# A change to a kernel

A Trainium2 kernel in raw Bass. Each change is traced through the code before it is run; then its result is given, and at the end why.

## The inputs

From the reference program:

~~~python
kernel_name = 'mk_prb_d2_jaxref_r8_19a2d9'
~~~

The reference program's inputs, by name, type and shape:

~~~text
L0_attn_x: float32 [8, 512, 128]
L0_attn_w_in: float32 [384, 128]
L0_attn_b_in: float32 [384]
L0_attn_w_out: float32 [128, 128]
L0_attn_b_out: float32 [128]
L0_ffn_weight_q: int8 [128, 128]
L0_ffn_weight_scale: float32 [128]
L0_ffn_bias: float32 [128]
L1_attn_Wk: float32 [128, 128]
L1_attn_bk: float32 [128]
L1_attn_Wq: float32 [128, 128]
L1_attn_bq: float32 [128]
L1_attn_Wv: float32 [128, 128]
L1_attn_bv: float32 [128]
L1_ffn_norm_scale: float32 [128]
L1_ffn_w_router: float32 [8, 128]
L1_ffn_w_up: float32 [8, 512, 128]
L1_ffn_w_down: float32 [8, 128, 256]
~~~

## The kernel

This version passes the check below. Parts that the changes do not touch are left out, as marked.

~~~python
from contextlib import ExitStack
import concourse.bass as bass
from concourse import mybir
F32 = mybir.dt.float32
BF16 = mybir.dt.bfloat16
I32 = mybir.dt.int32
U32 = mybir.dt.uint32
ALU = mybir.AluOpType
ACT = mybir.ActivationFunctionType
AX = mybir.AxisListType
P = 128
NB = 8
T = 512
NT = T // P
# ... lines 15 to 17 left out
HP = P // 2
NS = T // HP
HG = 4
STEPS = NA // HG
# ... lines 22 to 32 left out
NA_BANKS = 3
RING = 3
# ... lines 35 to 42 left out
def layer0(nc, ctx, x, w_inT, b_in, bv, w_outT, b_out, wqT, wscale, fbias, x1_dram, buf, later):
    parts_dram = nc.dram_tensor("parts_dram", [NB, 2, 2, NTERM, HP, T], BF16).ap()
    base_dram = nc.dram_tensor("base_dram", [NB, P, NT, P], F32).ap()
    def sb(name, shape, dt=F32):
        return ctx.enter_context(nc.sbuf_tensor(name, shape, dt))
    def sem(name):
        return ctx.enter_context(nc.semaphore(name))
# ... lines 50 to 52 left out
    wq = sb("wq", [P, P], BF16)
# ... lines 54 to 61 left out
    ident = buf["ident"]
# ... lines 63 to 84 left out
    xnT = [sb(f"xnT{i}", [P, T]) for i in range(2)]
# ... lines 86 to 99 left out
    x1s, dma_x1 = buf["x1s"], buf["x1_stored"]
    A = [ctx.enter_context(nc.psum_tensor(f"A{i}", [P, 512], F32)) for i in range(NA_BANKS)]
    SB = [ctx.enter_context(nc.psum_tensor(f"SB{i}", [P, 512], F32)) for i in range(NB_BANKS)]
    PV = ctx.enter_context(nc.psum_tensor("PV", [P, 512], F32))
    misc = ctx.enter_context(nc.psum_tensor("misc", [P, 512], F32))
# ... lines 105 to 108 left out
    dve_const dve_bn dve_ag dve_amax dve_xs dve_xr dve_ffn dve_max dve_mp dve_bv dve_rec dve_ctx dve_x1
    act_bq act_xnT act_xqT act_qf act_q1 act_kf act_k1 act_exp act_v act_pv act_mT act_ctxT
    pe_xnT pe_q pe_k pe_xqT pe_ffn pe_v pe_A pe_B pe_PV pe_mT pe_ctx pe_ctxT pe_out pe_bv""".split()
    s = {n: sem(n) for n in names}
    (dma_w, dma_rows, dma_x, dma_base_r, dma_base_w, dma_pq, dma_pk, dma_stack, dma_m, dma_later, pool_later,
     pool_const, dve_fill, pool_rs, pool_ve, pool_xn, pool_t1, pool_t2, pool_xq, pool_b0, pool_b1, pool_b2,
     pool_rq, pool_q2, pool_q3, pool_rk, pool_k2, pool_k3,
     dve_const, dve_bn, dve_ag, dve_amax, dve_xs, dve_xr, dve_ffn, dve_max, dve_mp, dve_bv, dve_rec, dve_ctx, dve_x1,
     act_bq, act_xnT, act_xqT, act_qf, act_q1, act_kf, act_k1, act_exp, act_v, act_pv, act_mT, act_ctxT,
     pe_xnT, pe_q, pe_k, pe_xqT, pe_ffn, pe_v, pe_A, pe_B, pe_PV, pe_mT, pe_ctx, pe_ctxT, pe_out, pe_bv) = (
# ... lines 119 to 124 left out
    block = ctx.enter_context(nc.Block())
    @block.sync
    def _(sp):
# ... lines 128 to 133 left out
        def store_parts(g, which):
            tile, runs, done, ready = ((qp, QRUNS, dma_pq, pool_q3), (kp, KRUNS, dma_pk, pool_k3))[which]
            sp.wait_ge(ready, g + 1)
            for par in range(2):
                for n, count, part, width in runs:
                    src = tile[HP * par:HP * par + HP, part:part + width, :]
                    if width < count:
                        src = src.to_broadcast([HP, count, T])
                    sp.dma_start(parts_dram[g, which, par, n:n + count].rearrange("n r t -> r n t"), src)\
                        .then_inc(done, 16)
        def load(g):
            pg = g % RING
            if g >= RING:
                sp.wait_ge(pe_B, SLOTS * (g - RING + 1))
            for which, tile, stored in ((0, Qs, dma_pq), (1, Ks, dma_pk)):
                sp.wait_ge(stored, PARTS * (g + 1))
                for par in range(2):
                    r0 = HP * par
                    sp.dma_start(tile[pg][r0:r0 + MROW].rearrange("r a t -> r (a t)"),
                                 parts_dram[g, which, par].rearrange("n (d a) t -> (n d) (a t)", a=NA))\
                        .then_inc(dma_stack, 16)
        def place_max(step):
            hg, pg = step % STEPS, step // STEPS % RING
# ... lines 157 to 159 left out
            for par in range(2):
                r0 = HP * par + MROW
                sp.dma_start(Qs[pg][r0:r0 + 2, HG * hg:HG * hg + HG, :].rearrange("r a (s q) -> r (a s) q", q=HP),
# ... lines 163 to 170 left out
        for row, src in ((ws_row, wscale), (bo_row, b_out), (fb_row, fbias)):
            sp.dma_start(row[:], src.partition_broadcast(P)).then_inc(dma_rows, 16)
# ... lines 173 to 193 left out
            place_max(STEPS * b + 1)
            if b > 0:
                sp.wait_ge(dve_x1, b)
                sp.dma_start(x1v[b - 1], x1s[:]).then_inc(dma_x1, 16)
            if g + 1 < NB:
                load_x(g + 1)
            if g < NB:
                store_parts(g, 0)
                store_parts(g, 1)
            if b + 1 < NB:
                place_max(STEPS * b + 2)
            if g < NB:
                load(g)
                sp.wait_ge(pool_b2, g + 1)
                sp.dma_start(base_dram[g], base2[:]).then_inc(dma_base_w, 16)
        sp.wait_ge(dma_x1, 16 * 2)
# ... lines 210 to 216 stand in the diff
        sp.wait_ge(dve_x1, NB)
        sp.dma_start(x1v[NB - 1], x1s[:]).then_inc(dma_x1, 16)
        sp.wait_ge(dma_later, 16 * (2 + len(later)))
    @block.gpsimd
    def _(pool):
        pool.memset(ident[:], 0.0).then_inc(pool_const, 1)
        pool.memset(mhalf[:], -0.5).then_inc(pool_const, 1)
        pool.memset(ident16[:], 0.0).then_inc(pool_const, 1)
        pool.memset(band[:], 0.0).then_inc(pool_const, 1)
        pool.wait_ge(pool_const, 4)
        for m in (ident, ident16):
            pool.affine_select(out=m[:], in_=m[:], compare_op=ALU.not_equal, fill=1.0, base=0,
                               pattern=[[-1, P]], channel_multiplier=1).then_inc(pool_const, 1)
        for half in range(2):
            pool.wait_ge(pool_const, 6 + 2 * half)
            near = band[HP * half:HP * half + HP, 0:HP]
# ... lines 233 to 238 left out
        def rstd_of(g):
            pool.wait_ge(dve_ag, NT * (g + 1))
            pool.tensor_scalar(veps[:], mv[:, :, 1], 1e-5, None, ALU.add).then_inc(pool_ve, 1)
            pool.wait_ge(pool_ve, g + 1)
            pool.tensor_tensor(rstd[:], veps[:], mhalf[:], ALU.pow).then_inc(pool_rs, 1)
        def norm(g):
            pool.wait_ge(pool_rs, g + 1)
            if g > 0:
                pool.wait_ge(pe_xnT, g)
# ... lines 248 to 250 left out
            for i in range(NT):
                pool.tensor_scalar(xn[:, i, :], xb[:, i, :], mv[:, i, 0:1], rstd[:, i:i + 1],
                                   ALU.subtract, ALU.mult).then_inc(pool_xn, 1)
        def base_x(g):
# ... lines 255 to 257 left out
            pool.tensor_tensor(base0[:], xb[:], xn[:], ALU.add).then_inc(pool_b0, 1)
        def quant_scale(g):
# ... lines 260 to 262 left out
            for i in range(NT):
                pool.tensor_scalar(t1[:, i, :], xn[:, i, :], xrec[:, i:i + 1], MAGIC, ALU.mult, ALU.add)\
# ... lines 265 to 275 left out
        def base_bias(g):
# ... lines 277 to 279 left out
            pool.tensor_tensor(base1[:], base0[:], bsum_row[:].unsqueeze(1).to_broadcast([P, NT, P]), ALU.add)\
                .then_inc(pool_b1, 1)
        def base_ffn(g):
# ... lines 283 to 286 left out
            pool.tensor_tensor(base2[:], base1[:], ffn[:], ALU.add).then_inc(pool_b2, 1)
# ... lines 288 to 313 left out
        pool.wait_ge(dve_const, 2)
# ... lines 315 to 339 left out
        for dst, value in ((buf["tri"], 1.0), (buf["ones"], 1.0), (buf["mhalf"], -0.5)):
            pool.memset(dst[:], value).then_inc(pool_later, 1)
        pool.wait_ge(pool_later, 3)
        pool.affine_select(out=buf["tri"][:], in_=buf["tri"][:], compare_op=ALU.is_gt, fill=0.0, base=0,
                           pattern=[[1, P]], channel_multiplier=-1).then_inc(pool_later, 1)
    @block.scalar
    def _(act):
        act.wait_ge(dma_w, 32)
        SC = float(HD) ** -0.5
        act.activation(bq_col[:], b_col[:, 0:1], ACT.Copy, scale=SC).then_inc(act_bq, 1)
        def evac_xnT(g):
            act.wait_ge(pe_xnT, g + 1)
            act.activation(xnT[g % 2][:], misc[:], ACT.Copy).then_inc(act_xnT, 1)
        def evac_q(g):
            act.wait_ge(pe_q, g + 1)
# ... lines 355 to 363 left out
        def evac_k(g):
            act.wait_ge(pe_k, g + 1)
# ... lines 366 to 372 left out
        def evac_xqT(g):
            act.wait_ge(pe_xqT, g + 1)
            act.activation(xqT[:], misc16, ACT.Copy).then_inc(act_xqT, 1)
        def evac_mT(step):
# ... lines 377 to 379 left out
            act.activation(mT[:, step % 2, :], misc16[0:2 * UNITS, 0:P], ACT.Copy).then_inc(act_mT, 1)
# ... lines 381 to 388 left out
        def evac_pv(step):
# ... lines 390 to 392 left out
            act.activation(cs[:, step % STEPS, :], PV[:], ACT.Copy).then_inc(act_pv, 1)
        def evac_v(g, odd, par):
            act.wait_ge(pe_v, g + 1)
            if g < 2:
                act.wait_ge(dve_const, 8)
# ... lines 398 to 403 left out
            act.activation(out, vals[rows, :, par], ACT.Copy).then_inc(act_v, 1)
        def evac_ctxT(g):
            act.wait_ge(pe_ctxT, g + 1)
            act.activation(ctxT[:], misc[:], ACT.Copy).then_inc(act_ctxT, 1)
# ... lines 408 to 451 left out
    def _(dve):
# ... lines 453 to 462 left out
        def scales(g):
# ... lines 464 to 466 left out
            nc.vector.tensor_scalar(xscale[:], amax[:], 1e-6, 1.0 / 127.0, ALU.max, ALU.mult).then_inc(dve_xs, 1)
            dve.wait_ge(dve_xs, g + 1)
            nc.vector.reciprocal(xrec[:], xscale[:]).then_inc(dve_xr, 1)
        def ffn_out(g, i):
# ... lines 471 to 475 left out
            nc.vector.scalar_tensor_tensor(ffn[:, i, :], misc[:, i * P:(i + 1) * P], xscale[:, i:i + 1],
                                           ws_row[:], ALU.mult, ALU.mult).then_inc(dve_ffn, 1)
        def maxima(step, n):
# ... lines 479 to 484 left out
            nc.vector.tensor_tensor_reduce(scores_of, scores_of, band[:, skip:skip + w], -1.0, 3e38, ALU.add, ALU.min,
                                           mneg[:, step % 2, col:col + 1]).then_inc(dve_max, 1)
        def max_parts(step):
# ... lines 488 to 492 left out
            nc.vector.tensor_reduce(upper, mneg[:, par, :].unsqueeze(2), AX.X, ALU.max).then_inc(dve_mp, 1)
            dve.wait_ge(dve_mp, 2 * step + 1)
            nc.vector.tensor_tensor(lower, mneg[:, par, :], upper, ALU.subtract).then_inc(dve_mp, 1)
        def context(g, half, bank):
# ... lines 497 to 503 left out
            nc.vector.tensor_tensor(ctxn[:, 2 * half:2 * half + 2, :].rearrange("p q (h d) -> p (q h) d", d=HD),
                                    v[:, :, 0:HD], rec[:, half, :].unsqueeze(2).to_broadcast([P, 2 * H, HD]),
                                    ALU.mult).then_inc(dve_ctx, 1)
        def out_x1(g):
            dve.wait_ge(pe_out, g + 1)
# ... lines 509 to 511 left out
            nc.vector.tensor_tensor(x1s[:].rearrange("p i d -> p (i d)"), misc[:],
                                    base_r[:].rearrange("p i d -> p (i d)"), ALU.add).then_inc(dve_x1, 1)
# ... lines 514 to 523 left out
        nc.vector.tensor_copy(wq[:], wq8[:].bitcast(mybir.dt.int8)).then_inc(dve_const, 1)
        nc.vector.tensor_copy(bv_wide[:], bv_col[:].to_broadcast([P, P])).then_inc(dve_bv, 1)
        nc.vector.tensor_tensor(fb_row[:], bo_row[:], fb_row[:], ALU.add).then_inc(dve_bv, 1)
        dve.wait_ge(dve_bv, 2)
        dve.wait_ge(pe_bv, 1)
        nc.vector.tensor_tensor(bsum_row[:], PV[:, 0:P], fb_row[:], ALU.add).then_inc(dve_const, 1)
        dve.wait_ge(pool_const, 10)
        nc.vector.tensor_copy(ends16[:, 0, :], band[:, 0:HP]).then_inc(dve_const, 1)
        nc.vector.tensor_copy(ends16[:, 1, :], band[:, 4 * HP:5 * HP]).then_inc(dve_const, 1)
# ... lines 533 to 537 left out
        for i in range(2):
            nc.vector.memset(Va[i][:], 0.0).then_inc(dve_const, 1)
        dve.wait_ge(dve_const, 6)
        for par in range(2):
            rows, col = slice(HP * par, HP * par + HP), 2 * HD * par + HD
            for i in range(2):
                nc.vector.memset(Va[i][rows, :, :, col:col + 1], 1.0).then_inc(dve_const, 1)
# ... lines 545 to 587 left out
    def _(pe):
        def turn_xn(g, before):
            pe.wait_ge(pool_xn, NT * (g + 1))
            pe.wait_ge(*before)
            for i in range(NT):
                mm = nc.tensor.transpose(misc[:, i * P:(i + 1) * P], xn[:, i, :], ident[:])
            mm.then_inc(pe_xnT, 1)
        def project(g, which, done, before):
            pe.wait_ge(act_xnT, g + 1)
            pe.wait_ge(*before)
            nc.tensor.matmul(misc[:], w_in[:, which * P:(which + 1) * P], xnT[g % 2][:], start=True, stop=True)\
                .then_inc(done, 1)
        def values(g, before):
            pe.wait_ge(act_xnT, g + 1)
            pe.wait_ge(*before)
            for i in range(NT):
                mm = nc.tensor.matmul(misc[:, i * P:(i + 1) * P], xnT[g % 2][:, i * P:(i + 1) * P],
                                      w_in[:, 2 * P:3 * P], start=True, stop=True)
            mm.then_inc(pe_v, 1)
        def turn_xq(g, before):
            pe.wait_ge(pool_xq, g + 1)
            pe.wait_ge(*before)
            for i in range(NT):
                mm = nc.tensor.transpose(misc16[:, i * P:(i + 1) * P], xq[:, i, :], ident16[:])
            mm.then_inc(pe_xqT, 1)
        def ffn_mm(g, before):
            pe.wait_ge(act_xqT, g + 1)
            pe.wait_ge(*before)
            for i in range(NT):
                mm = nc.tensor.matmul(misc[:, i * P:(i + 1) * P], xqT[:, i * P:(i + 1) * P], wq[:],
                                      start=True, stop=True)
            mm.then_inc(pe_ffn, 1)
        def piece(step, n):
# ... lines 621 to 628 left out
            for r0 in (0, HP):
                rows = slice(r0, r0 + MROW)
                mm = nc.tensor.matmul(A[k % NA_BANKS][r0:r0 + HP, 0:w], Qs[b % RING][rows, a, HP * sub:HP * sub + HP],
                                      Ks[b % RING][rows, a, lo:lo + w], start=True, stop=True)
            mm.then_inc(pe_A, 1)
# ... lines 634 to 637 left out
        def scores(b, u):
# ... lines 639 to 651 left out
            for r0 in (0, HP):
# ... lines 653 to 658 left out
                mm = nc.tensor.matmul(ends, ident16[rows, rows], masks, start=False, stop=True, skip_group_check=True)
            mm.then_inc(pe_B, 1)
        def attend(step, sub):
# ... lines 662 to 667 left out
            for c in range(HG):
                mm = nc.tensor.matmul(PV[32 * c:32 * c + 32, lo:lo + w], Va[b % 2][:, sub, HG * hg + c, :],
                                      Pb[:, group % 4, c, 0:w], start=sub == 0, stop=True, skip_group_check=True,
                                      tile_position=(0, 32 * c))
            mm.then_inc(pe_PV, 1)
        def turn_ctx(g, half, bank, before):
            pe.wait_ge(act_pv, STEPS * (g + 1))
            pe.wait_ge(*before)
            for q in range(2):
                for hg in range(STEPS):
                    k, qb = 2 * q + hg, 2 * half + q
                    mm = nc.tensor.transpose(bank[:, k * P:(k + 1) * P], cs[:, hg, qb * P:(qb + 1) * P], ident[:])
            mm.then_inc(pe_ctx, 1)
        def turn_ctxn(g, before):
            pe.wait_ge(dve_ctx, 2 * (g + 1))
            pe.wait_ge(*before)
            for qb in range(NT):
                mm = nc.tensor.transpose(misc[:, qb * P:(qb + 1) * P], ctxn[:, qb, :], ident[:])
            mm.then_inc(pe_ctxT, 1)
        def out_mm(g):
            pe.wait_ge(act_ctxT, g + 1)
            for i in range(NT):
                mm = nc.tensor.matmul(misc[:, i * P:(i + 1) * P], ctxT[:, i * P:(i + 1) * P], w_out[:],
                                      start=True, stop=True)
            mm.then_inc(pe_out, 1)
# ... lines 693 to 698 left out
        project(0, 0, pe_q, (act_xnT, 1))
        project(0, 1, pe_k, (act_q1, 1))
        turn_xn(1, (act_k1, 1))
        project(1, 0, pe_q, (act_xnT, 2))
        project(1, 1, pe_k, (act_q1, 2))
        turn_xq(0, (act_k1, 2))
        pe.wait_ge(dve_const, 4)
# ... lines 706 to 716 left out
        for b in range(NB):
            g = b + 2
            for u in range(SLOTS):
# ... lines 720 to 738 left out
                if g < NB:
                    if u == 33:
                        turn_xn(g, (dve_x1, b) if b > 0 else (act_mT, 2))
                    if u == 37:
                        project(g, 0, pe_q, (act_xnT, g + 1))
                    if u == 43:
                        project(g, 1, pe_k, (act_q1, g + 1))
# ... lines 746 to 751 left out
                    for group in (first, first + 1):
                        if group >= 0:
                            attend(group // NS, group % NS)
        for sub in (NS - 2, NS - 1):
            attend(NSTEP - 1, sub)
        turn_ctx(NB - 1, 0, misc, (dve_x1, NB - 1))
        turn_ctx(NB - 1, 1, A[0], (dve_max, UNITS * NSTEP))
        turn_ctxn(NB - 1, (dve_ctx, 2 * NB))
        out_mm(NB - 1)
NE = 8
HID = 256
TOPK = 2
TOKENS = NB * T
ROW = P + 2
CAP = TOKENS + P
NTILES = -(-(TOKENS * TOPK + NE * (P - 1)) // P // 8) * 8
# ... lines 768 to 774 stand in the diff
    buf["tri"] = sb("tri", [P, P], BF16)
    buf["ones"] = sb("ones", [P, P], BF16)
    buf["mhalf"] = sb("mhalf", [P, NT])
    buf["xb"] = [sb(f"xb{i}", [P, NT, P]) for i in range(2)]
    buf["x1s"] = sb("x1s", [P, NT, P])
    buf["x1_stored"] = ctx.enter_context(nc.semaphore("x1_stored"))
    return buf
def layer1(nc, ctx, x1, buf, xs, x2b, tab, w_up, w_dn, w_up_in, w_dn_in):
    def sb(name, shape, dt=F32):
# ... lines 784 to 794 stand in the diff
    dest_i = sb("dest_i", [P, NT * TOPK], I32)
    dest = sb("dest", [P, NT * TOPK])
    tile_i = sb("tile_i", [1, NTILES], I32)
    tile_f = sb("tile_f", [1, NTILES])
    nine_i = sb("nine_i", [1, NE + 1], I32)
    nine_f = sb("nine_f", [1, NE + 1])
    upto = sb("upto", [1, NE, NE])
    padrow = sb("padrow", [P, ROW])
    stats = sb("l1_stats", [P, NT, 6])
    mv = sb("l1_mv", [P, NT, 2])
    arg = sb("l1_arg", [P, 2, NT])
    inv = [sb(f"l1_inv{i}", [P, 2, NT]) for i in range(2)]
    mhalves = sb("l1_mhalves", [P, 2, NT])
    xn = [sb(f"l1_xn{i}", [P, NT, P]) for i in range(2)]
    junk = sb("l1_junk", [P, NT, P])
    ssq = sb("l1_ssq", [P, NT])
    base = [sb(f"l1_base{i}", [P, NT, P]) for i in range(2)]
    xnT = sb("l1_xnT", [P, T])
# ... lines 813 to 820 left out
    sc = sb("sc", [P, NT, NE])
# ... lines 822 to 830 left out
    M = [sb(f"M{i}", [P, NT, NE], BF16) for i in range(2)]
    S = [sb(f"S{i}", [P, NE], BF16) for i in range(2)]
    msum = sb("msum", [P, NE])
    Re = sb("Re", [P, NT, NE])
    prod = sb("prod", [P, NT, TOPK, NE])
    posf = sb("posf", [P, NT, TOPK])
    pos = [sb(f"pos{i}", [P, NT, TOPK], U32) for i in range(2)]
    pay = [sb(f"pay{i}", [P, TOPK, NT, ROW]) for i in range(2)]
    cnt = sb("cnt", [P, NE])
    padp = sb("padp", [1, NE])
    padi = sb("padi", [1, NE], I32)
    nt_a = sb("nt_a", [P, NE])
    nt_f = sb("nt_f", [P, NE])
    cprod = sb("cprod", [1, NE, NE])
    cum = sb("cum", [1, NE])
    vals = sb("vals", [1, NE + 1])
    cx = sb("cx", [1, NE])
    le = sb("le", [1, NTILES, NE])
    et = sb("et", [1, NTILES])
    oh9 = sb("oh9", [1, NTILES, NE + 1])
    pv9 = sb("pv9", [1, NTILES, NE + 1])
# ... lines 852 to 865 stand in the diff
    act_pay1, act_pay2, act_up, act_sq, act_xnT, act_q, act_k, act_exp, act_em, act_bqs = (
# ... lines 867 to 874 stand in the diff
    RB = 11
    ISC = float(P) ** -0.5
    def batches(eng, body):
        body(0, 0, False, 0)
        with eng.Fori(0, (NB - 2) // 2) as i:
            body(2 * i + 1, 1, False, i + 1)
            body(2 * i + 2, 0, False, i + 1)
        body(NB - 1, 1, True, 0)
    block = ctx.enter_context(nc.Block())
    @block.sync
    def _(sp):
        def wait(sem, value):
            sp.wait_ge(sem, value)
            if not isinstance(value, int):
                sp.sem_inc(sp_passed)
        xv = x1.rearrange("b (p i) d -> b p i d", i=NT)
        wait(buf["x1_stored"], 16 * NB)
        sp.dma_start(w_up[:], w_up_in).then_inc(dma_up, 16)
        sp.dma_start(w_dn[:], w_dn_in).then_inc(dma_dn, 16)
        wait(dve_const, 2)
        sp.dma_start(xs[NE * CAP:NE * CAP + P, :], padrow[:]).then_inc(dma_pad_hw, 16)
        def body(g, p, last, prior):
            if not last:
                wait(pool_base, g + 1)
                if not (isinstance(g, int) and g == 0):
# ... lines 900 to 910 left out
    def _(pool):
        def wait(sem, value):
            pool.wait_ge(sem, value)
            if not isinstance(value, int):
                pool.sem_inc(pool_passed)
        def root_0():
            wait(dve_ag, NT)
            pool.tensor_scalar(arg[:, 0, :], mv[:, :, 1], 1e-5, None, ALU.add).then_inc(pool_ve, 1)
            wait(pool_ve, 1)
            pool.tensor_tensor(inv[1][:, 0, :], arg[:, 0, :], mhalf[:], ALU.pow).then_inc(pool_inv, 1)
        def roots(g, pg):
            wait(act_sq, NT * (g + 1))
            pool.tensor_scalar(arg[:, 1, :], ssq[:], 1.0 / P, 1e-6, ALU.mult, ALU.add).then_inc(pool_me, 1)
            wait(dve_ag, NT * (g + 2))
            pool.tensor_scalar(arg[:, 0, :], mv[:, :, 1], 1e-5, None, ALU.add).then_inc(pool_ve, 1)
            wait(pool_me, g + 1)
            wait(pool_ve, g + 2)
            pool.tensor_tensor(inv[pg][:], arg[:], mhalves[:], ALU.pow).then_inc(pool_inv, 1)
        def base_of(g, pg):
            wait(dve_xn, NT * (g + 1))
            if not (isinstance(g, int) and g < 2):
                wait(dve_out, g - 1)
            pool.tensor_tensor(base[pg][:], xb[pg][:], xn[pg][:], ALU.add).then_inc(pool_base, 1)
        def scatter(g, p):
            wait(dve_rb, RB * (g + 1))
# ... lines 936 to 950 left out
        def body(g, p, last, prior):
            if not last:
                roots(g + 1, 1 - p)
                base_of(g + 1, 1 - p)
            scatter(g, p)
        batches(pool, body)
        for rows in dma_rows:
            wait(rows, 16 * TOPK * NT * NB // 2)
    @block.scalar
    def _(act):
        act.activation(bqs[:], bqc[:], ACT.Copy, scale=ISC).then_inc(act_bqs, 1)
        def squares(g, pg):
            act.wait_ge(pool_inv, g + 1)
            for i in range(NT):
                act.wait_ge(dve_xn, NT * g + i + 1)
# ... lines 966 to 972 stand in the diff
        def evac_k(g, pg):
            act.wait_ge(pe_k, g + 1)
            act.activation(kT[pg][:], QK[:], ACT.Identity, bias=bkc[:, 0:1]).then_inc(act_k, 1)
        def gate_exp(g):
            act.wait_ge(dve_ra, RA * (g + 1))
            act.wait_ge(dve_rb, RB * g)
            act.activation(em[:], dm[:], ACT.Exp).then_inc(act_em, 1)
        def rows_of(g, pg, before):
            act.wait_ge(dma_rows[pg], 16 * TOPK * NT * before)
            act.wait_ge(pool_inv, g + 2)
            for i in range(NT):
                act.activation(pay[pg][:, 0, i, 0:P], xn[pg][:, i, :], ACT.Copy, scale=inv[pg][:, 1, i:i + 1])\
                    .then_inc(act_pay1, 1)
            act.wait_ge(act_pay1, NT * (g + 1))
            act.activation(pay[pg][:, 1, :, 0:P], pay[pg][:, 0, :, 0:P], ACT.Copy).then_inc(act_pay2, 1)
        def scale_up(g):
            act.wait_ge(dma_up, 16)
            w = w_up[:, bass.ds(g, 1), :].rearrange("p a d -> p (a d)")
            act.activation(w, w, ACT.Copy, scale=nsc[:, 0:1]).then_inc(act_up, 1)
# ... lines 992 to 998 left out
        def body(g, p, last, prior):
            if not last:
                evac_xnT(g + 1)
            for kt in range(NT):
                act.wait_ge(dve_max, NT * g + kt + 1)
                act.wait_ge(pe_out, g)
# ... lines 1005 to 1017 left out
    def _(dve):
        def stat(g, pg):
            if not (isinstance(g, int) and g < 2):
                dve.wait_ge(dma_x, 16 * (g - 1))
            if not (isinstance(g, int) and g == 0):
                dve.wait_ge(pool_ve, g)
            for i in range(NT):
                nc.vector.bn_stats(stats[:, i, :], xb[pg][:, i, :]).then_inc(dve_bn, 1)
            for i in range(NT):
                dve.wait_ge(dve_bn, NT * g + i + 1)
                if not isinstance(g, int):
                    dve.sem_inc(dve_passed)
                nc.vector.bn_aggr(mv[:, i, :], stats[:, i, :]).then_inc(dve_ag, 1)
        def norm_of(g, pg):
            dve.wait_ge(pool_inv, g + 1)
            if not (isinstance(g, int) and g < 2):
                dve.wait_ge(act_pay2, g - 1)
            for i in range(NT):
                nc.vector.tensor_scalar(xn[pg][:, i, :], xb[pg][:, i, :], mv[:, i, 0:1], inv[1 - pg][:, 0, i:i + 1],
# ... lines 1037 to 1044 stand in the diff
                ins.then_inc(dve_ra, 1)
                done[0] = done[0] + 1
                if wait:
# ... lines 1048 to 1057 stand in the diff
                step(nc.vector.max_index(ix[:, i, :], mx[:, i, :], sc[:, i, :]), i == NT - 1)
            step(nc.vector.tensor_copy(ixf[:], ix[:]))
            step(nc.vector.tensor_tensor(oh[pg][:], iota8[:].unsqueeze(1).unsqueeze(1).to_broadcast([P, NT, TOPK, NE]),
                                         ixf[:, :, 0:TOPK].unsqueeze(3).to_broadcast([P, NT, TOPK, NE]), ALU.is_equal))
            step(nc.vector.tensor_tensor(M[pg][:], oh[pg][:, :, 0, :], oh[pg][:, :, 1, :], ALU.add), False)
            step(nc.vector.tensor_tensor(dm[:], mx[:, :, 1], mx[:, :, 0], ALU.subtract))
        def ranks(g, last):
            dve.wait_ge(pe_rank, g + 1)
            if last:
# ... lines 1067 to 1073 stand in the diff
            def step(ins, wait=True):
                ins.then_inc(dve_rb, 1)
                done[0] = done[0] + 1
                if wait:
                    dve.wait_ge(dve_rb, done[0])
            dve.wait_ge(act_pay2, g + 1)
            done[0] = done[0] + 1
            dve.wait_ge(dve_rb, done[0])
            step(nc.vector.tensor_tensor(prod[:], oh[p][:], Re[:].unsqueeze(2).to_broadcast([P, NT, TOPK, NE]),
                                         ALU.mult))
            step(nc.vector.tensor_reduce(posf[:], prod[:], AX.X, ALU.add))
            step(nc.vector.tensor_copy(pos[p][:], posf[:]), False)
            step(nc.vector.tensor_reduce(msum[:], M[p][:].rearrange("p i e -> p e i"), AX.X, ALU.add))
            step(nc.vector.tensor_tensor(S[1 - p][:], S[p][:], msum[:], ALU.add), False)
            step(nc.vector.tensor_scalar(dest[:], dest[:], float(TOPK * NT), None, ALU.add))
            dve.wait_ge(act_em, g + 1)
            step(nc.vector.tensor_scalar(den[:], em[:], 1.0, None, ALU.add))
            step(nc.vector.tensor_copy(
                pay[p][:, :, :, P + 1].bitcast(I32).rearrange("p k i -> p i k"),
                dest[:].rearrange("p (i k) -> p i k", k=TOPK)))
            step(nc.vector.reciprocal(pay[p][:, 0, :, P], den[:]))
            step(nc.vector.tensor_tensor(pay[p][:, 1, :, P], em[:], pay[p][:, 0, :, P], ALU.mult), False)
        stat(0, 0)
# ... lines 1097 to 1103 stand in the diff
        nc.vector.tensor_copy(iota8[:], iota8i[:]).then_inc(dve_const, 1)
        nc.vector.tensor_scalar(ebase[:], iota8i[:], float(CAP), None, ALU.mult).then_inc(dve_const, 1)
        nc.vector.tensor_scalar(dest[:], dest_i[:], -float(TOPK * NT), None, ALU.add).then_inc(dve_const, 1)
        nc.vector.tensor_copy(tile_f[:], tile_i[:]).then_inc(dve_const, 1)
        nc.vector.tensor_copy(nine_f[:], nine_i[:]).then_inc(dve_const, 1)
        nc.vector.memset(S[0][:], 0.0).then_inc(dve_const, 1)
        dve.wait_ge(dve_const, 9)
        nc.vector.tensor_tensor(upto[:], iota8[0:1, :].unsqueeze(1).to_broadcast([1, NE, NE]),
                                iota8[0:1, :].unsqueeze(2).to_broadcast([1, NE, NE]), ALU.is_le).then_inc(dve_const, 1)
        evac_v(0, 0)
        norm_of(1, 1)
        dve.wait_ge(dve_const, 10)
        route_a(0, 0)
        fin = [0]
        def step(ins, wait=True):
            ins.then_inc(dve_fin, 1)
            fin[0] += 1
            if wait:
# ... lines 1122 to 1128 stand in the diff
            o = 1 - p
            if last:
                ranks(g, last)
                rows_to_pad()
            for kt in range(NT):
                dve.wait_ge(pe_S, NT * g + kt + 1)
                dve.wait_ge(act_exp, NT * g)
                nc.vector.tensor_reduce(mneg[:, kt:kt + 1], Sb[kt][:], AX.X, ALU.max, negate=True)\
                    .then_inc(dve_max, 1)
            if not last:
                ranks(g, last)
                stat(g + 2, p)
            for kt in range(NT):
                dve.wait_ge(act_exp, NT * g + kt + 1)
                dve.wait_ge(pe_out, g)
                nc.vector.reciprocal(srec[:, kt:kt + 1], ssum[:, kt:kt + 1]).then_inc(dve_rec, 1)
                dve.wait_ge(dve_rec, NT * g + kt + 1)
                dve.wait_ge(dve_v, g + 1)
                nc.vector.tensor_scalar(vs[:, kt, :], v[p][:, kt, :], srec[:, kt:kt + 1], ISC, ALU.mult, ALU.mult)\
# ... lines 1148 to 1153 left out
            dve.wait_ge(pe_out, g + 1)
            dve.wait_ge(pool_base, g + 1)
            nc.vector.tensor_tensor(x2b[:, bass.ds(g * NT, NT), :], OU[:].rearrange("p (i d) -> p i d", i=NT),
                                    base[p][:], ALU.add).then_inc(dve_out, 1)
        batches(dve, body)
        step(nc.vector.tensor_scalar(nt_a[:], cnt[:], 1.0 / P, (P - 1) / P - (P - 1) / (2 * P), ALU.mult, ALU.add))
        step(nc.vector.tensor_scalar(nt_f[:], nt_a[:], MAGIC, MAGIC, ALU.add, ALU.subtract))
        step(nc.vector.tensor_tensor(cprod[:], upto[:], nt_f[0:1, :].unsqueeze(1).to_broadcast([1, NE, NE]), ALU.mult))
        step(nc.vector.tensor_reduce(cum[:], cprod[:], AX.X, ALU.add))
        step(nc.vector.tensor_tensor(cx[:], cum[:], nt_f[0:1, :], ALU.subtract))
        step(nc.vector.scalar_tensor_tensor(vals[:, 0:NE], cx[:], -float(P), ebase[0:1, :], ALU.mult, ALU.add), False)
        step(nc.vector.memset(vals[:, NE:NE + 1], float(NE * CAP)))
        step(nc.vector.tensor_tensor(le[:], cum[:].unsqueeze(1).to_broadcast([1, NTILES, NE]),
                                     tile_f[:].unsqueeze(2).to_broadcast([1, NTILES, NE]), ALU.is_le))
        step(nc.vector.tensor_reduce(et[:], le[:], AX.X, ALU.add))
        step(nc.vector.tensor_tensor(oh9[:], nine_f[:].unsqueeze(1).to_broadcast([1, NTILES, NE + 1]),
                                     et[:].unsqueeze(2).to_broadcast([1, NTILES, NE + 1]), ALU.is_equal))
        step(nc.vector.tensor_tensor(pv9[:], oh9[:], vals[:].unsqueeze(1).to_broadcast([1, NTILES, NE + 1]), ALU.mult))
        step(nc.vector.tensor_reduce(bt[:], pv9[:], AX.X, ALU.add))
        step(nc.vector.scalar_tensor_tensor(bt2[:], tile_f[:], float(P), bt[:], ALU.mult, ALU.add))
        step(nc.vector.tensor_scalar(tab[:, 0, :], bt2[:], float(NE * CAP), None, ALU.min), False)
        step(nc.vector.tensor_scalar(tab[:, 1, :], et[:], float(NE - 1), None, ALU.min))
    @block.tensor
    def _(pe):
# ... lines 1178 to 1183 stand in the diff
        def rank(g, p, last):
# ... lines 1185 to 1199 stand in the diff
        def q(g):
            pe.wait_ge(act_xnT, g + 1)
            pe.wait_ge(act_k, g)
            nc.tensor.matmul(QK[:], wq[:], xnT[:], start=True, stop=True).then_inc(pe_q, 1)
        def k(g):
            pe.wait_ge(act_q, g + 1)
# ... lines 1206 to 1227 stand in the diff
                rank(g, p, last)
            else:
                turn(g + 1, o)
            pe.wait_ge(act_k, g + 1)
            pe.wait_ge(act_exp, NT * g)
            for kt in range(NT):
                nc.tensor.matmul(Sb[kt][:], kT[p][:, kt * P:(kt + 1) * P], qT[p][:], start=True, stop=True)\
                    .then_inc(pe_S, 1)
            if not last:
                rank(g, p, last)
# ... lines 1238 to 1244 stand in the diff
            for i in range(NT):
                for kt in range(NT):
                    mm = nc.tensor.matmul(OU[:, i * P:(i + 1) * P], pr[:, kt, i * P:(i + 1) * P], vs[:, kt, :],
                                          start=kt == 0, stop=kt == NT - 1)
            mm.then_inc(pe_out, 1)
        batches(pe, body)
def experts(nc, ctx, xs, yk, w_up, w_dn, tab, ident):
    def sb(name, shape, dt=F32):
        return ctx.enter_context(nc.sbuf_tensor(name, shape, dt))
    def sem(name):
        return ctx.enter_context(nc.semaphore(name))
    R = 8
    xt = [sb(f"xt{i}", [P, ROW]) for i in range(R)]
    xT = [sb(f"xT{i}", [P, P]) for i in range(2)]
    sg = [sb(f"sg{i}", [P, HID]) for i in range(2)]
    h = [sb(f"h{i}", [P, HID]) for i in range(2)]
    hT = [sb(f"hT{i}", [P, HID]) for i in range(2)]
    y = [sb(f"y{i}", [P, P]) for i in range(R)]
    XT = [ctx.enter_context(nc.psum_tensor(f"XT{i}", [P, 512], F32)) for i in range(2)]
    UP = [ctx.enter_context(nc.psum_tensor(f"UP{i}", [P, 512], F32)) for i in range(2)]
    HT = [ctx.enter_context(nc.psum_tensor(f"HT{i}", [P, 512], F32)) for i in range(2)]
    DN = [ctx.enter_context(nc.psum_tensor(f"DN{i}", [P, 512], F32)) for i in range(2)]
    act_table, act_xT, act_silu, act_y, dve_h, dve_hT, pe_xT, pe_up, pe_hT, pe_dn = (
        sem("ex_" + n) for n in "table xT silu yo h hT pxT pup phT pdn".split())
# ... lines 1269 to 1276 left out
    def lag(t0, t, n):
        return not isinstance(t0, int) or t0 + t >= n
    def more(t0, r):
        return not isinstance(t0, int) or t0 + r + 1 < NTILES
    block = ctx.enter_context(nc.Block())
    @block.sync
    def _(sp):
        def wait(sem, value):
            sp.wait_ge(sem, value)
            if not isinstance(value, int):
# ... lines 1287 to 1297 left out
    def _(pool):
        def wait(sem, value):
            pool.wait_ge(sem, value)
            if not isinstance(value, int):
# ... lines 1302 to 1313 left out
    def _(act):
        def evac_xT(t, r):
            act.wait_ge(pe_xT, t + 1)
            act.activation(xT[r % 2][:], XT[r % 2][:, 0:P], ACT.Copy).then_inc(act_xT, 1)
        def evac_y(t, r):
            act.wait_ge(pe_dn, t + 1)
            act.activation(y[r][:], DN[r % 2][:, 0:P], ACT.Copy).then_inc(act_y, 1)
# ... lines 1321 to 1340 left out
    def _(dve):
# ... lines 1342 to 1344 left out
        def body(t0, i):
            for r in range(R):
# ... lines 1347 to 1350 left out
                nc.vector.scalar_tensor_tensor(h[r % 2][:], sg[r % 2][:], xt[r][:, P:P + 1], UP[r % 2][:, 0:HID],
                                               ALU.mult, ALU.mult).then_inc(dve_h, 1)
# ... lines 1353 to 1355 left out
    def _(pe):
# ... lines 1357 to 1361 left out
        def turn_h(t, r, some):
# ... lines 1363 to 1365 left out
            for j in range(2):
                mm = nc.tensor.transpose(HT[r % 2][:, j * P:(j + 1) * P], h[r % 2][:, j * P:(j + 1) * P], ident[:])
            mm.then_inc(pe_hT, 1)
        def down(t, r, some, e):
# ... lines 1370 to 1372 left out
            for j in range(2):
                mm = nc.tensor.matmul(DN[r % 2][:, 0:P], hT[r % 2][:, j * P:(j + 1) * P],
                                      w_dn[:, bass.ds(e * 2 + j, 1), :].rearrange("p a d -> p (a d)"),
                                      start=j == 0, stop=j == 1)
            mm.then_inc(pe_dn, 1)
# ... lines 1378 to 1408 left out
def combine(nc, ctx, yk, x2b, out):
    yb = ctx.enter_context(nc.sbuf_tensor("yb", [P, NB, NT, TOPK, P], F32))
    ysum = ctx.enter_context(nc.sbuf_tensor("ysum", [P, NB, NT, P], F32))
    res = ctx.enter_context(nc.sbuf_tensor("res", [P, NB, NT, P], F32))
    loaded = [ctx.enter_context(nc.semaphore(f"cb_load{b}")) for b in range(NB)]
    added, done, stored = (ctx.enter_context(nc.semaphore("cb_" + n)) for n in ("added", "done", "stored"))
    yv = yk.rearrange("(p b i k) d -> b p (i k d)", p=P, b=NB, i=NT)
    ov = out.rearrange("b (p i) d -> b p (i d)", i=NT)
    block = ctx.enter_context(nc.Block())
# ... lines 1418 to 1422 left out
    def _(dve):
        for b in range(NB):
            dve.wait_ge(loaded[b], 16)
            nc.vector.tensor_tensor(ysum[:, b], yb[:, b, :, 0, :], yb[:, b, :, 1, :], ALU.add).then_inc(added, 1)
            dve.wait_ge(added, b + 1)
            nc.vector.tensor_tensor(res[:, b], ysum[:, b], x2b[:, b * NT:(b + 1) * NT, :], ALU.add).then_inc(done, 1)
    @block.scalar
    def _(act):
        for b in range(NB):
            act.wait_ge(done, b + 1)
            act.dma_start(ov[b], res[:, b].rearrange("p i d -> p (i d)")).then_inc(stored, 16)
        act.wait_ge(stored, 16 * NB)
def build(nc, x, w_inT, b_in, bv0, w_outT, b_out, wqT, wscale, fbias, WqT, bq, WkT, bk, WvT, bv, nscale, wrT,
          w_up_in, w_dn_in, out):
    x1 = nc.dram_tensor("x1_dram", [NB, T, P], F32).ap()
    xs = nc.dram_tensor("expert_rows", [NE * CAP + P, ROW], F32).ap()
    yk = nc.dram_tensor("results", [TOKENS * TOPK, P], F32).ap()
    with ExitStack() as outer:
        def sb(name, shape, dt=F32):
# ... lines 1442 to 1448 stand in the diff
            layer0(nc, ctx, x, w_inT, b_in, bv0, w_outT, b_out, wqT, wscale, fbias, x1, buf, later)
        x2b = sb("x2b", [P, NB * NT, P])
        tab = sb("tab", [1, 2, NTILES], I32)
        w_up = sb("w_up", [P, NE, 2 * HID])
        w_dn = sb("w_dn", [P, NE * 2, P])
        with ExitStack() as ctx:
            layer1(nc, ctx, x1, buf, xs, x2b, tab, w_up, w_dn, w_up_in, w_dn_in)
        with ExitStack() as ctx:
            experts(nc, ctx, xs, yk, w_up, w_dn, tab, buf["ident"])
        with ExitStack() as ctx:
            combine(nc, ctx, yk, x2b, out)
def by_parity(w):
    import numpy as np
    parts = w.reshape((3, H // 2, 2, HD) + w.shape[1:])
    qk = np.moveaxis(parts[:2], 1, 3).reshape((2 * P,) + w.shape[1:])
    v = np.moveaxis(parts[2], 0, 1).reshape((P,) + w.shape[1:])
    return np.concatenate([qk, v])
def kernel(**inputs):
# ... lines 1467 to 1470 left out
    arrays = {
# ... lines 1472 to 1474 left out
        "WqT": a["L1_attn_Wq"].T, "bq": a["L1_attn_bq"], "WkT": a["L1_attn_Wk"].T, "bk": a["L1_attn_bk"],
        "WvT": a["L1_attn_Wv"].T, "bv": a["L1_attn_bv"],
        "nscale": a["L1_ffn_norm_scale"], "wrT": a["L1_ffn_w_router"].T,
# ... lines 1478 to 1488 left out
~~~

## The check

Each version is built for the chip and then run in the instruction-level simulator with its race detector on. The run must end, and the outputs must be finite and agree with the reference within bounds. A version can fail by a data race, a semaphore race, a deadlock, NaN or inf, wrong values, a read of memory that it has not written, or a refusal by the build. The simulator fills memory that was never written with NaN and refuses most reads of bytes that still belong to an earlier tile. The race detector takes semaphore waits and drains, with what follows from them, as order. Queue order serves between TensorE's matmuls and transposes, except in the row-tile case below; on another engine it does not order a compute instruction's write after an earlier compute instruction's read, whatever the distance. It also counts as data races, when nothing orders them, two engines on one PSUM bank and 32-partition quadrant, reads included; two matmuls from different row tiles of one tiling mode into one bank and quadrant; and two Pool instructions in which different Q7 cores both read or both write the same 16 partitions, the cores being counted from each operand's start partition. A wait on an engine's compute instruction covers its earlier compute instructions. Most reads of SBUF or PSUM bytes last written under another tensor's name are refused, padding included.

## Change 1, to the kernel above

~~~diff
--- before.py
+++ after.py
@@ -210,7 +210,7 @@
         for i in range(2):
             sp.dma_start(buf["xb"][i][:], x1_dram[i].rearrange("(p i) d -> p i d", i=NT)).then_inc(dma_later, 16)
         for dst, src in later:
-            sp.dma_start(dst[:], src).then_inc(dma_later, 16)
+            sp.dma_start(dst[:] if dst is not buf["wvr"] else dst[:, 0:P], src).then_inc(dma_later, 16)
         sp.wait_ge(dve_x1, NB - 1)
         sp.wait_ge(dma_base_w, 16 * NB)
         sp.dma_start(base_r[:], base_dram[NB - 1]).then_inc(dma_base_r, 16)
@@ -768,7 +768,8 @@
 def layer1_inputs(nc, ctx):
     def sb(name, shape, dt=F32):
         return ctx.enter_context(nc.sbuf_tensor("l1_" + name, shape, dt))
-    buf = {n: sb(n, [P, P]) for n in ("wq", "wk", "wv", "bvr")}
+    buf = {n: sb(n, [P, P]) for n in ("wq", "wk", "bvr")}
+    buf["wvr"] = sb("wvr", [P, P + NE])
     buf.update({n: sb(n, [P, 1]) for n in ("bqc", "bkc", "nsc")})
     buf["wr"] = sb("wr", [P, NE])
     buf["ident"] = sb("ident", [P, P])
@@ -784,11 +785,10 @@
         return ctx.enter_context(nc.sbuf_tensor(name, shape, dt))
     def sem(name):
         return ctx.enter_context(nc.semaphore(name))
-    wq, wk, wv, bvr, bqc, bkc, nsc, wr = (
-        buf[n] for n in ("wq", "wk", "wv", "bvr", "bqc", "bkc", "nsc", "wr"))
+    wq, wk, wvr, bvr, bqc, bkc, nsc, wr = (
+        buf[n] for n in ("wq", "wk", "wvr", "bvr", "bqc", "bkc", "nsc", "wr"))
     ident, tri, ones, mhalf, xb = (buf[n] for n in ("ident", "tri", "ones", "mhalf", "xb"))
     bqs = sb("l1_bqs", [P, 1])
-    wrs = sb("l1_wrs", [P, NE])
     iota8i = sb("iota8i", [P, NE], I32)
     iota8 = sb("iota8", [P, NE])
     ebase = sb("ebase", [P, NE])
@@ -852,14 +852,15 @@
     bt = sb("bt", [1, NTILES])
     bt2 = sb("bt2", [1, NTILES])
     Sb = [ctx.enter_context(nc.psum_tensor(f"l1_S{i}", [P, 512], F32)) for i in range(NT)]
-    XV = ctx.enter_context(nc.psum_tensor("l1_XV", [P, 512], F32))
+    XR = ctx.enter_context(nc.psum_tensor("l1_XR", [P, 1024], F32))
+    XV, RT = XR[:, 0:512], XR[:, 512 + 2 * (P + NE):1024]
+    blocks = XR[:].rearrange("p (b w) -> p b w", b=2)[:, :, 0:2 * (P + NE)].rearrange("p b (i w) -> p b i w", i=2)
     QK = ctx.enter_context(nc.psum_tensor("l1_QK", [P, 512], F32))
-    RT = ctx.enter_context(nc.psum_tensor("l1_RT", [P, 512], F32))
     OU = ctx.enter_context(nc.psum_tensor("l1_OU", [P, 512], F32))
     sp_passed, pool_passed, dve_passed = (sem("l1s_passed_" + n) for n in ("sp", "pool", "dve"))
     names = """x pad_hw const cdve ve rms_e inv base pay1 pay2 up sq xnT qT kT exp em bqs
         bn ag xn max v rec vs out ra rb fin
-        p_xnT p_q p_k p_v p_r p_rank p_S p_out p_cnt sc_dma pad_dma""".split()
+        p_xnT p_q p_k p_v p_rank p_S p_out p_cnt sc_dma pad_dma""".split()
     s = {n: sem("l1s_" + n) for n in names}
     dma_x, dma_pad_hw, dma_up, dma_dn = s["x"], s["pad_hw"], sem("l1s_w_up"), sem("l1s_w_dn")
     pool_const, pool_ve, pool_me, pool_inv, pool_base = (s[n] for n in "const ve rms_e inv base".split())
@@ -867,8 +868,8 @@
         s[n] for n in "pay1 pay2 up sq xnT qT kT exp em bqs".split())
     dve_const, dve_bn, dve_ag, dve_xn, dve_max, dve_v, dve_rec, dve_vs, dve_out, dve_ra, dve_rb, dve_fin = (
         s[n] for n in "cdve bn ag xn max v rec vs out ra rb fin".split())
-    pe_xnT, pe_q, pe_k, pe_v, pe_r, pe_rank, pe_S, pe_out, pe_cnt = (
-        s[n] for n in "p_xnT p_q p_k p_v p_r p_rank p_S p_out p_cnt".split())
+    pe_xnT, pe_q, pe_k, pe_v, pe_rank, pe_S, pe_out, pe_cnt = (
+        s[n] for n in "p_xnT p_q p_k p_v p_rank p_S p_out p_cnt".split())
     dma_rows, dma_pads = [sem(f"l1s_rows{i}") for i in range(2)], s["pad_dma"]
     NCP = 5
     RA = 13
@@ -966,7 +967,7 @@
                 act.activation(junk[:, i, :], xn[pg][:, i, :], ACT.Square, accum_out=ssq[:, i:i + 1]).then_inc(act_sq, 1)
         def evac_xnT(g):
             act.wait_ge(pe_xnT, g + 1)
-            act.activation(xnT[:], XV[:], ACT.Copy).then_inc(act_xnT, 1)
+            act.activation(xnT[:], XV, ACT.Copy).then_inc(act_xnT, 1)
         def evac_q(g, pg):
             act.wait_ge(pe_q, g + 1)
             act.activation(qT[pg][:], QK[:], ACT.Identity, bias=bqs[:, 0:1], scale=ISC).then_inc(act_q, 1)
@@ -1037,8 +1038,9 @@
                                         ALU.subtract, ALU.mult).then_inc(dve_xn, 1)
         def evac_v(g, pg):
             dve.wait_ge(pe_v, g + 1)
-            nc.vector.tensor_tensor(v[pg][:], XV[:].rearrange("p (i d) -> p i d", i=NT),
-                                    bvr[:].unsqueeze(1).to_broadcast([P, NT, P]), ALU.add).then_inc(dve_v, 1)
+            nc.vector.tensor_tensor(v[pg][:].rearrange("p (b i) d -> p b i d", b=2), blocks[:, :, :, 0:P],
+                                    bvr[:].unsqueeze(1).unsqueeze(1).to_broadcast([P, 2, 2, P]), ALU.add)\
+                .then_inc(dve_v, 1)
         def route_a(g, pg):
             done = [RA * g]
             def step(ins, wait=True):
@@ -1048,10 +1050,11 @@
                     dve.wait_ge(dve_ra, done[0])
                     if not isinstance(g, int):
                         dve.sem_inc(dve_passed)
-            dve.wait_ge(pe_r, g + 1)
+            dve.wait_ge(pe_v, g + 1)
             dve.wait_ge(act_em, g)
-            step(nc.vector.tensor_tensor(sc[:], RT[:, 0:NT * NE].rearrange("p (i e) -> p i e", e=NE),
-                                         inv[pg][:, 1, :].unsqueeze(2).to_broadcast([P, NT, NE]), ALU.mult))
+            step(nc.vector.tensor_tensor(sc[:].rearrange("p (b i) e -> p b i e", b=2), blocks[:, :, :, P:P + NE],
+                                         inv[pg][:, 1, :].rearrange("p (b i) -> p b i", b=2).unsqueeze(3)
+                                         .to_broadcast([P, 2, 2, NE]), ALU.mult))
             for i in range(NT):
                 step(nc.vector.max(mx[:, i, :], sc[:, i, :]), i == NT - 1)
             for i in range(NT):
@@ -1067,7 +1070,7 @@
                 dve.wait_ge(pe_cnt, 1)
             if not (isinstance(g, int) and g == 0):
                 dve.wait_ge(dve_rb, RB * g)
-            nc.vector.tensor_tensor(Re[:], RT[:, 64:64 + NT * NE].rearrange("p (i e) -> p i e", e=NE),
+            nc.vector.tensor_tensor(Re[:], RT[:, 0:NT * NE].rearrange("p (i e) -> p i e", e=NE),
                                     ebase[:].unsqueeze(1).to_broadcast([P, NT, NE]), ALU.add).then_inc(dve_rb, 1)
         def route_b(g, p):
             done = [RB * g]
@@ -1097,7 +1100,7 @@
         nc.vector.memset(padrow[:], 0.0).then_inc(dve_const, 1)
         dve.wait_ge(dve_const, 1)
         nc.vector.memset(padrow[:, P + 1:P + 2].bitcast(I32), TOKENS * TOPK).then_inc(dve_const, 1)
-        nc.vector.tensor_scalar(wrs[:], wr[:], nsc[:, 0:1], None, ALU.mult).then_inc(dve_const, 1)
+        nc.vector.tensor_scalar(wvr[:, P:P + NE], wr[:], nsc[:, 0:1], None, ALU.mult).then_inc(dve_const, 1)
         norm_of(0, 0)
         stat(1, 1)
         dve.wait_ge(pool_const, NCP)
@@ -1122,7 +1125,7 @@
                 dve.wait_ge(dve_fin, fin[0])
         def rows_to_pad():
             dve.wait_ge(pe_cnt, 1)
-            step(nc.vector.tensor_copy(cnt[:], RT[:, 128:128 + NE]))
+            step(nc.vector.tensor_copy(cnt[:], RT[:, 64:64 + NE]))
             step(nc.vector.tensor_tensor(padp[:], cnt[0:1, :], ebase[0:1, :], ALU.add))
             step(nc.vector.tensor_copy(padi[:], padp[:]), False)
         def body(g, p, last, prior):
@@ -1178,6 +1181,8 @@
         def turn(g, pg):
             pe.wait_ge(dve_xn, NT * (g + 1))
             pe.wait_ge(dve_v, g)
+            if not (isinstance(g, int) and g == 0):
+                pe.wait_ge(dve_ra, RA * (g - 1) + 1)
             for i in range(NT):
                 mm = nc.tensor.transpose(XV[:, i * P:(i + 1) * P], xn[pg][:, i, :], ident[:])
             mm.then_inc(pe_xnT, 1)
@@ -1185,15 +1190,17 @@
             pe.wait_ge(dve_ra, RA * (g + 1))
             if not (isinstance(g, int) and g == 0):
                 pe.wait_ge(dve_rb, RB * g)
-            for i in range(NT):
-                out = RT[:, 64 + i * NE:64 + (i + 1) * NE]
-                nc.tensor.matmul(out, tri[:], M[p][:, i, :], start=True, stop=False)
-                for j in range(i):
-                    nc.tensor.matmul(out, ones[:], M[p][:, j, :], start=False, stop=False)
-                mm = nc.tensor.matmul(out, ones[:], S[p][:], start=False, stop=True)
+            out = RT[:, 0:NT * NE]
+            nc.tensor.matmul(out, tri[:], M[p][:].rearrange("p i e -> p (i e)"), start=True, stop=True)
+            for j in range(NT - 1):
+                nc.tensor.matmul(out[:, (j + 1) * NE:], ones[:], M[p][:, j, :].unsqueeze(1)
+                                 .to_broadcast([P, NT - 1 - j, NE]), start=False, stop=True,
+                                 skip_group_check=True)
+            mm = nc.tensor.matmul(out, ones[:], S[p][:].unsqueeze(1).to_broadcast([P, NT, NE]), start=False, stop=True,
+                                  skip_group_check=True)
             mm.then_inc(pe_rank, 1)
             if last:
-                out = RT[:, 128:128 + NE]
+                out = RT[:, 64:64 + NE]
                 for j in range(NT):
                     nc.tensor.matmul(out, ones[:], M[p][:, j, :], start=j == 0, stop=False)
                 nc.tensor.matmul(out, ones[:], S[p][:], start=False, stop=True).then_inc(pe_cnt, 1)
@@ -1206,22 +1213,14 @@
             nc.tensor.matmul(QK[:], wk[:], xnT[:], start=True, stop=True).then_inc(pe_k, 1)
         def values(g):
             for i in range(NT):
-                mm = nc.tensor.matmul(XV[:, i * P:(i + 1) * P], xnT[:, i * P:(i + 1) * P], wv[:],
+                mm = nc.tensor.matmul(blocks[:, i // 2, i % 2, :], xnT[:, i * P:(i + 1) * P], wvr[:],
                                       start=True, stop=True)
             mm.then_inc(pe_v, 1)
-        def router(g):
-            if not (isinstance(g, int) and g == 0):
-                pe.wait_ge(dve_rb, RB * (g - 1) + 1)
-            for i in range(NT):
-                mm = nc.tensor.matmul(RT[:, i * NE:(i + 1) * NE], xnT[:, i * P:(i + 1) * P], wrs[:],
-                                      start=True, stop=True)
-            mm.then_inc(pe_r, 1)
         turn(0, 0)
         q(0)
+        pe.wait_ge(dve_const, 3)
         values(0)
         k(0)
-        pe.wait_ge(dve_const, 3)
-        router(0)
         def body(g, p, last, prior):
             o = 1 - p
             if last:
@@ -1238,7 +1237,6 @@
             if not last:
                 q(g + 1)
                 values(g + 1)
-                router(g + 1)
                 k(g + 1)
             pe.wait_ge(dve_vs, NT * (g + 1))
             pe.wait_ge(dve_out, g)
@@ -1442,7 +1440,8 @@
             return outer.enter_context(nc.sbuf_tensor(name, shape, dt))
         buf = layer1_inputs(nc, outer)
         column = {"bqc": bq, "bkc": bk, "nsc": nscale}
-        later = [(buf[n], src) for n, src in (("wq", WqT), ("wk", WkT), ("wv", WvT), ("wr", wrT))]
+        later = [(buf[n], src) for n, src in (("wq", WqT), ("wk", WkT), ("wr", wrT))]
+        later += [(buf["wvr"], WvT)]
         later += [(buf[n], column[n].rearrange("(p a) -> p a", a=1)) for n in column]
         later += [(buf[n], src.partition_broadcast(P)) for n, src in (("bvr", bv),)]
         with ExitStack() as ctx:
~~~

### Trace

**Step 1. The hunks.**
- Layer 0 loads: `wvr` takes its DMA into `dst[:, 0:P]`.
- `layer1_inputs`: `wv` goes, and `wvr` is [128, 136]. `wrs` goes from `layer1`.
- PSUM: `XR` is [P, 1024], two banks. `XV` is columns 0:512, `RT` is 784:1024, and `blocks` is four 136-column blocks at 0, 136, 512 and 648. The separate `RT` bank goes.
- Semaphore `p_r`/`pe_r` goes.
- `evac_xnT` reads `XV`. `evac_v` and the first step of `route_a` read `blocks`, and `route_a` waits on `pe_v`.
- `ranks` reads `RT[:, 0:32]`; the counts move to `RT[:, 64:72]`.
- The scaled router weights go to `wvr[:, 128:136]`.
- `turn` gains a wait on `dve_ra`.
- `rank` has one opening matmul and then broadcast accumulations.
- `values` writes 136 columns per block. `router` is removed with its wait, and `dve_const >= 3` moves ahead of `values(0)`.
- `later` lists `wvr` in place of `wv`.

**Step 2. Are all 136 columns of `wvr` written before use?** Columns 0:128 come from the DMA, under that name. Columns 128:136 come from `nc.vector.tensor_scalar(wvr[:, P:P + NE], wr[:], nsc[:, 0:1], ...)`, the third increment of `dve_const`. `pe.wait_ge(dve_const, 3)` stands before `values(0)`. The list still holds four matrices, so `16 * (2 + len(later))` is unchanged, and layer 0's sync queue waits for it. The weight bytes are covered.

**Step 3. Shapes and banks.** The banks are `Sb` four, `XR` two, `QK` one and `OU` one: eight. Blocks 0 and 1 take 0:272 of bank 0. Blocks 2 and 3 take 512:784 of bank 1. `RT` starts at 512 + 272 = 784, also in bank 1. No 136-column output crosses a bank. `evac_v` has free dimensions 2, 2, 128 and `route_a` has 2, 2, 8, each with one PSUM input. The flat block order is b*2 + i, matching `blocks[:, i // 2, i % 2, :]`. These operands fit.

**Step 4. Does the new `rank` compute the old sums?** The first matmul covers all 32 columns with `start=True`, setting their bits. For j = 0, 1, 2 the outputs are columns 8:32, 16:32 and 24:32, each adding `ones` times `M[j]`. Tile 3 therefore gets j = 0, 1, 2, and tile 0 none. `S` is then added to all. The broadcast counts are 3, 2, 1 and 4 times 8, equal to the output widths. On the last trip the count group's start clears bits in bank 1, but the rank sums are finished and their data stays. The values agree.

**Step 5. Can `turn(g+1)` overwrite blocks still being read?** It writes bank 0 only. `evac_v(g)` is covered by `pe.wait_ge(dve_v, g)` at its own index. The score read is the first step of `route_a`, so `RA * (g - 1) + 1` covers it: for `turn(1)` the value is 1, for `turn(2)` 14. `RA` stays 13, one step for one step. This hazard was given its wait.

**Step 6. Can `rank(g)` write bank 1 while VectorE reads blocks 2 and 3?** `pe.wait_ge(dve_ra, RA * (g + 1))` waits for all of `route_a(g)`, and `turn(g+1)` waits for `evac_v(g)`. For the previous rank result, `pe.wait_ge(dve_rb, RB * g)` covers the read of g - 1. The last trip has no turn, but `evac_v(7)` must precede `dve_ra` 104 if it precedes `route_a(7)` on VectorE, as `evac_v(0)` does; that later placement is in the unprinted lines. No fault is shown here.

**Step 7. What went away with `router`?** The removed lines were `pe.wait_ge(dve_rb, RB * (g - 1) + 1)`. Called as `router(g + 1)`, that meant `dve_rb >= RB * g + 1`, which is the completion of the `Re` read in `ranks(g)`. It ordered the next write to the old `RT` bank after that read. Is there now a write to the `RT` bank at the same place?

`values(g + 1)` writes `blocks[:, 1, 0, :]` and `blocks[:, 1, 1, :]`, both in bank 1 with all 128 partitions. `ranks(g)` reads `RT[:, 0:32]`, bank 1 columns 272:304, also all 128 partitions. Columns are disjoint, but bank and quadrants are the same.

**Step 8. Trip g = 0 on TensorE.** The order is `turn(1, 1)`, four score matmuls, `rank(0, 0, False)` ending in `pe_rank` 1, then `q(1)`, then `values(1)`.
- `q(1)` waits for `act_xnT` 2 and `act_k` 1.
- `act_xnT` 2 comes from `evac_xnT(1)`, first in ScalarE's `body(0)`, which needs only `pe_xnT` 2 and ScalarE's earlier work.
- `act_k` 1 comes from `evac_k(0)`, which needs `pe_k` 1.
- `values(1)` contains no wait.

On VectorE, `body(0)` first does four maxima over `Sb`, then `ranks(0)`: wait `pe_rank` 1, read `RT`, increment `dve_rb` to 1. None of TensorE's waits between `rank(0)` and `values(1)` reaches `dve_rb` 1. The first later ones found are `dve_vs` and `dve_out`, after `values(1)` and `k(1)`.

**Step 9. Could some indirect edge supply the order?** `evac_xnT(1)` opens the printed body, ahead of the exponentials. The printed ScalarE wait on `dve_rb` is `RB * g` in `gate_exp(g)`, which for g = 0 is zero. The unprinted prologue would have to wait on a read that itself follows `pe_rank` 1; the printed ScalarE helpers have no such wait. The middle trip g = 3 is the same: `values(4)` needs `act_xnT` 5 and `act_k` 4, while the read increments `dve_rb` to 34. At g = 7 there is no following `values`, so trips 0 to 6 are exposed.

The PSUM page of the Trainium skill says TensorE writing and VectorE reading one bank and quadrant collide even at disjoint columns, and the hardware does not arbitrate. VectorE also reads `RT` late, after four 512-column maxima, while TensorE has only `q(1)` before its write.

**Step 10. Remaining places.** ScalarE's read of `XV` is followed by `values` only through `act_xnT`, so bank 0 is ordered. `rows_to_pad` follows `pe_cnt` 1 on the last trip, with no later bank 1 write printed. No build refusal or waiting cycle appears.

**Step 11. Weighing.** The one fault found is the lost order between the VectorE read in `ranks(g)` and the bank 1 write of `values(g + 1)`. It holds from the first trip. Values might still come out right in the simulator, because columns differ, but the detector counts the shared bank. The forecast is a data race, met first at `values(1)` against `ranks(0)`.

Verdict before the run: it fails with a data race (chance of passing: 5 in 100).

### Result

The version failed with a data race.

~~~text
PsumBankConflict: PSUM bank conflict (core 0): DVE READ(l1_XR) and the earlier PE WRITE(l1_XR) both use PSUM bank 5, partitions 0-31, and nothing orders them: the earlier instruction is PE instruction #3901 and engine DVE is only synchronized with PE instructions through #3896.
Prior Instruction I-10360 :  PE Matmult out=[dt.float32@l1_XR_set+648:[[1024, 128], [1, 136]]] in=[dt.float32@l1_wvr_set:[[136, 128], [1, 136]], dt.float32@l1_xnT_set+384:[[512, 128], [1, 128]]] start_tensor_calc=True stop_tensor_calc=True tile_size=(128, 128) tile_position=(0, 0)  update:S[l1s_p_v]++1
Current Instruction I-9760 : DVE TensorTensor wait:S[l1s_p_rank]>=1 out=[dt.float32@Re_set:[[32, 128], [1, 32]]] in=[dt.float32@l1_XR_set+784:[[1024, 128], [1, 32]], dt.float32@ebase_set:[[8, 128], [0, 4], [1, 8]]] op=AluOpType.add  update:S[l1s_rb]++1
~~~

## Trying a fix

Steps 7 to 9 found it. PE #3901, at `l1_XR_set+648`, is `values(1)`'s `i == 3` block; DVE's read at 784 is `ranks(0)`, ordered after PE only through #3896. A repair restores the removed `dve_rb` wait, now ahead of the matmuls of `values`.

~~~diff
--- before.py
+++ after.py
@@ -1213,4 +1213,6 @@
             nc.tensor.matmul(QK[:], wk[:], xnT[:], start=True, stop=True).then_inc(pe_k, 1)
         def values(g):
+            if not (isinstance(g, int) and g == 0):
+                pe.wait_ge(dve_rb, RB * (g - 1) + 1)
             for i in range(NT):
                 mm = nc.tensor.matmul(blocks[:, i // 2, i % 2, :], xnT[:, i * P:(i + 1) * P], wvr[:],
~~~

The wait in `values(g + 1)` counts `RB * g + 1`, the increment of the `Re` read in `ranks(g)`, so bank 5 is free in trips 0 to 6. No cycle shows: that read needs `pe_S` and `pe_rank`, both issued earlier on TensorE, and trip 0's values skip the wait. The main remaining risk is the left-out placement of `evac_v(g + 1)`, likely before `route_a(g + 1)`, on which the last `rank` relies. A pass is likely. Chance of passing: 89 in 100.

The patched version passed the check.

The pass confirms that the restored wait orders `values(g + 1)` after the `Re` read; the patched version was not run on a chip. It cures the fault. Blocks 0 and 1, in the other bank, now wait too, an overlap given up. "trip 0's values skip the wait" is false: `values(0)` precedes the trips, and trip 0 calls `values(1)`, which waits for 1. The place of `evac_v(g + 1)` was guessed from left-out lines.

## Why change 1 failed

The rule that decides comes from the check and from the PSUM page of the Trainium skill: two engines may not use one bank and quadrant at once, even at disjoint columns. Before the change `values` wrote a bank apart from `RT`, and the wait in `router` protected the `Re` read. On a chip the harm comes when the accesses overlap: the page measured `PSUM_COLLISION` and wrong reads.

The trace in hindsight. The forecast was right. Step 7 decided it, by asking what the wait in the removed `router` had ordered and finding `blocks[:, 1, ...]` in the same bank as `RT`; step 8 holds that no other TensorE wait replaces it, and the message bears out the pair in step 11. Step 6 leaned on left-out lines for the place of `evac_v(7)`, and step 9 for the ScalarE prologue. The result settles step 9's doubt for trip 0, and the patched version ran without a conflict at step 6's place. One detail of step 8 is false: `pe.wait_ge(dve_out, g)` counts zero in trip 0, so of the two later waits it names only `dve_vs` reaches the read; the verdict does not turn on it.

To carry over. When a change puts PSUM regions into one bank or deletes a wait, list every access to that bank and check that any two by different engines that touch the same quadrant are still ordered, reads included, even at disjoint columns.
